# A change to a kernel

A Trainium2 kernel in Tile. Each change is traced through the code before it is run; then its result is given, and at the end why.

## The kernel

This version passes the check below. Parts that the changes do not touch are left out, as marked.

~~~python
# ... lines 1 to 3 stand in the diff
import concourse.tile as tile
from concourse import mybir
from concourse._compat import with_exitstack
from concourse.masks import make_identity
F32 = mybir.dt.float32
F32R = mybir.dt.float32r
AF = mybir.ActivationFunctionType
ALU = mybir.AluOpType
AX = mybir.AxisListType
PSUM = bass.MemoryType.PSUM
DRAM = bass.MemoryType.DRAM
P = 128
T = 512
GROUP = 8
HEADS = 8
D = 32
QUAD = 4
KG = HEADS * D // P
EPS = 1e-5
def group_norm_scales(nc, small, psum, tag, stats, gmat, eps_t):
    out = []
    for k in range(stats.shape[1]):
        mv = small.tile([P, 2], F32, name="gn_mv")
        nc.vector.bn_aggr(mv, stats[:, k, :, :].rearrange("p a s -> p (a s)"))
        ps = psum.tile([P, T], F32, name="gn_mean_ps", tag=tag)
        nc.tensor.matmul(ps[:, 0:1], lhsT=gmat, rhs=mv[:, 0:1], start=True, stop=True)
        sc = small.tile([P, 2], F32, name="gn_sc", bufs=4)
        nc.vector.tensor_copy(sc[:, 0:1], ps[:, 0:1])
        d = small.tile([P, 1], F32, name="gn_d")
        nc.vector.tensor_sub(d, mv[:, 0:1], sc[:, 0:1])
        e = small.tile([P, 1], F32, name="gn_e")
        nc.vector.scalar_tensor_tensor(e, d, d, mv[:, 1:2], ALU.mult, ALU.add)
        ps2 = psum.tile([P, T], F32, name="gn_var_ps", tag=tag)
        nc.tensor.matmul(ps2[:, 0:1], lhsT=gmat, rhs=e, start=True, stop=True)
        sd = small.tile([P, 1], F32, name="gn_sd")
        nc.scalar.activation(sd, ps2[:, 0:1], AF.Sqrt, bias=eps_t)
        nc.vector.reciprocal(sc[:, 1:2], sd)
        out.append(sc)
    return out
class Slots:
    def __init__(self):
        self.now = 0
        self.waiting = []
    def start(self, slot, gen):
        self.waiting.append([slot, gen])
    def run(self):
        for entry in list(self.waiting):
            if entry[0] <= self.now:
                try:
                    entry[0] = self.now + (next(entry[1]) or 1)
# ... lines 54 to 64 stand in the diff
    KD = DI // P
    R = w["W_dtT"].shape[0]
    NP = w["W_xpT"].shape[1]
    N = (NP - R) // 2
    HID = w["W1T"].shape[1]
# ... lines 70 to 91 stand in the diff
        return t
    def load_vec(name, src, k):
        t = wp.tile([P, k], F32, name=name)
        nc.sync.dma_start(t, src.rearrange("(k p) -> p k", p=P))
        return t
    gamma = load_vec("gamma", w["gamma"], KC)
    beta = load_vec("beta", w["beta"], KC)
    w_in = load_rows("w_in", w["W_inT"], KC)
    conv_w = wp.tile([P, KD, TAPS], F32, name="conv_w")
    nc.sync.dma_start(conv_w, w["conv_w"].rearrange("(k p) o t -> p k (o t)", p=P))
    conv_b = load_vec("conv_b", w["conv_b"], KD)
    w_xp = load_rows("w_xp", w["W_xpT"], KD)
    b_dt = load_vec("b_dt", w["b_dt"], KD)
# ... lines 105 to 111 stand in the diff
    b_1 = load_vec("b_1", w["b1"], KH)
    w_2 = load_rows("w_2", w["W2T"], KH)
    b_2 = load_vec("b_2", w["b2"], KC)
# ... lines 115 to 453 stand in the diff
        self.v = pool.tile([groups, P, L // P, P], F32, name="v_dram")
        self.x = pool.tile([groups, P, L], F32, name="x_dram")
    def image(self, b):
        return self.x[b * KG : (b + 1) * KG].rearrange("g c t -> (g c) t")
def load_stack(nc, dst, src, which):
    src = src.rearrange("s c h t -> s c (h t)")
    dst = dst.rearrange("p h t -> p (h t)").bitcast(F32)
    for i in range(2):
        if which:
            nc.sync.dma_start(dst[2 * i * D : 2 * (i + 1) * D, :], src.rearrange("s c x -> (s c) x"))
        else:
            for j in range(2):
                nc.sync.dma_start(dst[(2 * i + j) * D : (2 * i + j + 1) * D, :], src[i])
@with_exitstack
def attention_block(ctx, tc, b, stats, consts, w, out, scratch, range_t):
    nc = tc.nc
    ident, gmat, _, eps_t = consts
    C, L = out.shape
    KC = C // P
    NT = L // T
# ... lines 474 to 476 left out
    wp = ctx.enter_context(tc.tile_pool(name=f"l1w{b}", bufs=1))
    ps_s = ctx.enter_context(tc.tile_pool(name=f"l1pss{b}", bufs=2, space=PSUM))
    ps_a = ctx.enter_context(tc.tile_pool(name=f"l1psa{b}", bufs=1, space=PSUM))
    ps_2 = ctx.enter_context(tc.tile_pool(name=f"l1ps2{b}", bufs=1, space=PSUM))
    ps_o = ctx.enter_context(tc.tile_pool(name=f"l1pso{b}", bufs=1, space=PSUM))
# ... lines 482 to 486 left out
    p1 = ctx.enter_context(tc.tile_pool(name=f"l1p1{b}", bufs=1))
    p2 = ctx.enter_context(tc.tile_pool(name=f"l1p2{b}", bufs=2))
    kp = ctx.enter_context(tc.tile_pool(name=f"l1k{b}", bufs=NT + 1))
    ep = ctx.enter_context(tc.tile_pool(name=f"l1e{b}", bufs=6))
    keys = {}
# ... lines 492 to 503 left out
        with tc.tile_pool(name=f"l1p{b}", bufs=2) as pp:
# ... lines 505 to 528 left out
                halves = pp.tile([P, 2, KC, T], F32R, name="halves")
# ... lines 530 to 573 left out
    tiles = {}
# ... lines 575 to 601 left out
    def values(s):
        i, c = divmod(s, NC)
        g = i // NT
        if c == 0:
            tiles[i].po = ps_o.tile([P, T], F32, name="po")
        for h in range(4):
            nc.tensor.matmul(
                tiles[i].po[h * D : (h + 1) * D, :],
                lhsT=v[:, c, g * P + h * D : g * P + (h + 1) * D],
                rhs=todo[s].e[h // 2][:, h % 2, :],
                start=(c == 0),
                stop=(c == NC - 1),
            )
        del todo[s]
# ... lines 616 to 620 left out
            tile_.acc = ps_a.tile([P, 2, T], F32, name="acc")
# ... lines 622 to 625 left out
        acc, acc_p = tile_.acc, tile_.acc_p
# ... lines 627 to 642 left out
        acc = p1.tile([P, 3, T], F32, name="acc_sb")
        nc.vector.tensor_copy(acc[:, 0:2, :], d.acc)
        nc.vector.tensor_add(acc[:, 2, :], d.acc_2, d.acc_p[:, 0, :])
        po = p1.tile([P, T], F32, name="po_sb")
# ... lines 647 to 650 left out
        ps = ps_2.tile([P, T], F32, name="sums_ps", tag="a2")
# ... lines 652 to 657 left out
        nc.scalar.activation(res, res, AF.Identity, bias=b_qkv[:, 2 * KC + g : 2 * KC + g + 1])
        yield
        at = b * KG * NT + i
# ... lines 661 to 671 left out
    with tc.manual_schedule():
        logits(0)
        s = 0
        while s <= S or side.waiting:
# ... lines 676 to 698 left out
    ps = ctx.enter_context(tc.tile_pool(name="range_ps", bufs=1, space=PSUM))
# ... lines 700 to 714 left out
def attention_any_range(ctx, tc, consts, w, out, scratch):
    nc = tc.nc
    ident = consts[0]
    groups, _, L = scratch.x.shape
    B, C, _ = out.shape
    NT = L // T
# ... lines 721 to 723 left out
    p1 = ctx.enter_context(tc.tile_pool(name="g1", bufs=1))
    p2 = ctx.enter_context(tc.tile_pool(name="g2", bufs=2))
    ps = ctx.enter_context(tc.tile_pool(name="gps", bufs=2, space=PSUM))
# ... lines 727 to 731 left out
    with tc.For_i(0, groups, 1) as g:
# ... lines 733 to 737 left out
        bias = p1.tile([P, 1], F32, name="g_bias")
        nc.vector.tensor_copy(bias, bv.rearrange("p b g -> p (b g)")[:, bass.ds(g, 1)])
        with tc.For_i(0, NT, 1) as t:
# ... lines 741 to 745 left out
            for h in range(4):
# ... lines 747 to 764 left out
                po = ps.tile([2 * D, T], F32, name="g_po", bufs=1)
# ... lines 766 to 773 left out
                r = p2.tile([D, T], F32, name="g_r")
                nc.vector.reciprocal(r, po[D : 2 * D, :])
                nc.vector.tensor_mul(o[h * D : (h + 1) * D, :], po[0:D, :], r)
            nc.vector.scalar_tensor_tensor(o, o, bias, x, ALU.add, ALU.add)
            nc.sync.dma_start(out[bass.ds(g, 1), :, bass.ds(t * T, T)].rearrange("o c t -> (o c) t"), o)
@with_exitstack
def conv_preact_kernel(ctx: ExitStack, tc: tile.TileContext, x: bass.AP, w: dict, out: bass.AP):
    nc = tc.nc
    B, C, L = x.shape
    KC = C // P
    NT = L // T
    const = ctx.enter_context(tc.tile_pool(name="const", bufs=1))
    ident = const.tile([P, P], F32, name="ident")
    make_identity(nc, ident)
    gmat = const.tile([P, P], F32, name="gmat")
    nc.sync.dma_start(gmat, w["group_mean"])
    lnmat = const.tile([P, P], F32, name="lnmat")
    nc.vector.memset(lnmat, 1.0 / C)
    eps_t = const.tile([P, 1], F32, name="eps_t")
    nc.vector.memset(eps_t, EPS)
# ... lines 794 to 810 stand in the diff
def kernel(**inputs):
    import concourse.bacc as bacc
    import numpy as np
    from concourse.bass_utils import run_bass_kernel_spmd
    given = {n: np.asarray(a) for n, a in inputs.items()}
    B, C, H, W = given["x"].shape
    arrays = {"x": given["x"].reshape(B, C, H * W)}
    for name in ("gamma", "beta", "conv_w", "conv_b", "b_dt", "D", "b1", "b2"):
        arrays[name] = given[f"L0_conv_{name}"]
    for name in ("W_in", "W_xp", "W_dt", "W_out", "W1", "W2"):
        arrays[f"{name}T"] = given[f"L0_conv_{name}"].T
    arrays["qkv_wT"] = given["L1_conv_qkv_w"].T
    arrays["qkv_b"] = given["L1_conv_qkv_b"]
    qkv = np.arange(3 * C).reshape(3 * KG, 4, D)
    qkv[: 2 * KG] = qkv[: 2 * KG].transpose(0, 2, 1).reshape(2 * KG, 4, D)
    for name in ("qkv_wT", "qkv_b"):
        arrays[name] = arrays[name][..., qkv.reshape(-1)]
    arrays["group_mean"] = np.kron(np.eye(P // GROUP), np.ones((GROUP, GROUP))).astype(np.float32) / GROUP
    A_log = given["L0_conv_A_log"]
    R, (DI, N) = given["L0_conv_W_dt"].shape[1], A_log.shape
    arrays["A_log"] = A_log.reshape(-1, P // QUAD, QUAD, N // QUAD, QUAD).transpose(1, 4, 0, 2, 3).reshape(P, -1)
    arrays["sum4"] = np.kron(np.eye(P // QUAD), np.ones((QUAD, 1))).astype(np.float32)
    order = np.arange(P).reshape(P // QUAD, QUAD).T.reshape(-1)
# ... lines 834 to 837 left out
    pick = np.zeros((64 + R + 2 * N, N // QUAD, P // QUAD, QUAD), np.float32)
# ... lines 839 to 852 left out
~~~

## The check

Each version is built for the chip and then run in the instruction-level simulator with its race detector on. The run must end, and the outputs must be finite and agree with the reference within bounds. A version can fail by a data race, a semaphore race, a deadlock, NaN or inf, wrong values, a read of memory that it has not written, or a refusal by the build. The simulator fills memory that was never written with NaN and refuses most reads of bytes that still belong to an earlier tile. Tile gives a tile its slot at its first write; tiles of one tag take their slots in the order in which the code first writes them, while other ready work may be reordered; a deadlock over slots is found when the kernel is built.

## Change 1, to the kernel above

~~~diff
--- before.py
+++ after.py
@@ -1,3 +1,4 @@
+import heapq
 import math
 from contextlib import ExitStack
 import concourse.bass as bass
@@ -54,11 +55,148 @@
                 except StopIteration:
                     self.waiting.remove(entry)
         self.now += 1
+class Ring:
+    def __init__(self, pool, shape, name, bufs, dtype=F32, free=False):
+        self.make = lambda: pool.tile(shape, dtype, name=name, tag=name, bufs=bufs)
+        self.bufs, self.free = bufs, free
+        self.asked = 0
+        self.given = []
+class Buf:
+    def __init__(self, ring=None, parts=1, tile=None):
+        self.ring, self.parts, self.tile = ring, parts, tile
+        self.left, self.free, self.given = 0, 0.0, False
+    def __getitem__(self, part):
+        return (self, part)
+class Plan:
+    HANDOVER = 0.2
+    TABLE = 1.3
+    TABLES = {"exp": "natural_log_exp_and_others", "gelu": "gelu_and_others", "silu": "silu_and_others"}
+    class Task:
+        pass
+    def __init__(self, nc):
+        self.nc = nc
+        self.tasks = []
+        self.writer, self.readers = {}, {}
+    @staticmethod
+    def keys(items):
+        for item in items:
+            if isinstance(item, Buf):
+                for part in range(item.parts):
+                    yield item, part
+            else:
+                yield item
+    def add(self, engine, due, cost, emit, reads=(), writes=(), tables=(), lands=0.0):
+        task = Plan.Task()
+        task.engine, task.due, task.cost, task.emit = engine, due, cost, emit
+        task.tables, task.lands, task.at = tables, lands, len(self.tasks)
+        deps = set()
+        reads, writes = list(self.keys(reads)), list(self.keys(writes))
+        for key in reads:
+            deps.add(self.writer.get(key))
+        for key in writes:
+            deps.add(self.writer.get(key))
+            deps.update(self.readers.get(key, ()))
+        for key in reads:
+            self.readers.setdefault(key, []).append(task)
+        for key in writes:
+            self.writer[key], self.readers[key] = task, []
+        deps -= {None, task}
+        task.deps, task.behind = len(deps), []
+        task.ready, task.start = 0.0, None
+        for dep in deps:
+            dep.behind.append(task)
+        task.bufs = list({id(b): b for b, _ in reads + writes}.values())
+        for buf in task.bufs:
+            if buf.ring and not buf.left:
+                buf.turn = buf.ring.asked
+                buf.ring.asked += 1
+            buf.left += 1
+        self.tasks.append(task)
+    def room(self, task, now):
+        for buf in task.bufs:
+            ring = buf.ring
+            if not ring or buf.given:
+                continue
+            if not ring.free and len(ring.given) < buf.turn:
+                return False
+            if len(ring.given) >= ring.bufs:
+                old = ring.given[-ring.bufs]
+                if old.left or old.free > now:
+                    return False
+        return True
+    def order(self):
+        waiting = {}
+        for task in self.tasks:
+            waiting.setdefault(task.engine, [])
+            if not task.deps:
+                waiting[task.engine].append(task)
+        free = dict.fromkeys(waiting, 0.0)
+        times, now = [0.0], 0.0
+        table = None
+        out = []
+        dues = sorted(self.tasks, key=lambda task: task.due)
+        oldest = 0
+        while len(out) < len(self.tasks):
+            now = heapq.heappop(times)
+            while times and times[0] <= now:
+                heapq.heappop(times)
+            for engine, tasks in waiting.items():
+                if free[engine] > now:
+                    continue
+                while dues[oldest].start is not None and oldest + 1 < len(dues):
+                    oldest += 1
+                best = None
+                for task in tasks:
+                    if task.ready <= now and task.due <= dues[oldest].due + HORIZON:
+                        rank = (task.due + (SWITCH if task.tables and table not in task.tables else 0), task.at)
+                        if (best is None or rank < best[0]) and self.room(task, now):
+                            best = rank, task
+                if best is None:
+                    continue
+                task = best[1]
+                tasks.remove(task)
+                out.append(task)
+                task.table = None
+                end = now + task.cost
+                if task.tables and table not in task.tables:
+                    table = task.table = task.tables[0]
+                    end += self.TABLE
+                task.start = now
+                free[engine] = end
+                done = end + task.lands
+                heapq.heappush(times, end)
+                heapq.heappush(times, now)
+                task.new = [buf for buf in task.bufs if buf.ring and not buf.given]
+                for buf in task.new:
+                    buf.ring.given.append(buf)
+                    buf.given = True
+                for buf in task.bufs:
+                    buf.left -= 1
+                    buf.free = max(buf.free, done + self.HANDOVER)
+                    if not buf.left:
+                        heapq.heappush(times, buf.free)
+                for other in task.behind:
+                    other.deps -= 1
+                    other.ready = max(other.ready, done + (0 if other.engine == engine else self.HANDOVER))
+                    if not other.deps:
+                        waiting[other.engine].append(other)
+                        heapq.heappush(times, other.ready)
+        return out
+    def issue(self):
+        for task in self.order():
+            if task.table:
+                self.nc.scalar.preload_act_table_set(self.TABLES[task.table])
+            for buf in task.new:
+                buf.tile = buf.ring.make()
+            task.emit()
+SWITCH = 2
+HORIZON = 24
 @with_exitstack
-def mamba_block(ctx, tc, b, x, stats_in, stats_out, consts, w, out):
+def mamba_stage(ctx, tc, xs, stats_out, consts, w, outs):
     nc = tc.nc
     ident, gmat, lnmat, eps_t = consts
-    C, L = x.shape
+    IMAGES = len(xs)
+    C, L = xs[0].shape
     KC = C // P
     NT = L // T
     DI = w["conv_w"].shape[0]
@@ -70,22 +208,47 @@
     KH = HID // P
     TAPS = w["conv_w"].shape[2]
     HALO = TAPS - 1
-    PAIRS = KD // 2
     NQ = N // QUAD
+    PQ = P // QUAD
     LOW = 64
     NS = LOW + NP
-    wp = ctx.enter_context(tc.tile_pool(name=f"l0w{b}", bufs=1))
-    p1 = ctx.enter_context(tc.tile_pool(name=f"l0p1{b}", bufs=1))
-    p2 = ctx.enter_context(tc.tile_pool(name=f"l0p2{b}", bufs=2))
-    p3 = ctx.enter_context(tc.tile_pool(name=f"l0p3{b}", bufs=3))
-    rowp = ctx.enter_context(tc.tile_pool(name=f"l0r{b}", bufs=NQ))
-    drp = ctx.enter_context(tc.tile_pool(name=f"l0dr{b}", bufs=2, space=DRAM))
-    ps_y = ctx.enter_context(tc.tile_pool(name=f"l0psy{b}", bufs=1, space=PSUM))
-    ps_d = ctx.enter_context(tc.tile_pool(name=f"l0psd{b}", bufs=1, space=PSUM))
-    ps_a = ctx.enter_context(tc.tile_pool(name=f"l0psa{b}", bufs=2, space=PSUM))
-    ps_bn = ctx.enter_context(tc.tile_pool(name=f"l0psbn{b}", bufs=1, space=PSUM))
-    ps_f = ctx.enter_context(tc.tile_pool(name=f"l0psf{b}", bufs=2, space=PSUM))
-    ps_b = ctx.enter_context(tc.tile_pool(name=f"l0psb{b}", bufs=1, space=PSUM))
+    wp = ctx.enter_context(tc.tile_pool(name="l0w", bufs=1))
+    sb = ctx.enter_context(tc.tile_pool(name="l0s", bufs=2))
+    dr = ctx.enter_context(tc.tile_pool(name="l0d", bufs=2, space=DRAM))
+    ps = ctx.enter_context(tc.tile_pool(name="l0ps", bufs=2, space=PSUM))
+    def ring(name, bufs, n=1, pool=None, rows=P, dtype=F32, free=False):
+        return Ring(pool or sb, [rows, T] if n == 1 else [rows, n, T], name, bufs, dtype, free)
+    mm = ring("mm", 3, pool=ps, free=True)
+    r_yn, r_u, r_z = ring("yn", 3, KC), ring("u", KD + 1), ring("z", KD)
+    r_xm = Ring(sb, [P, HALO + T], "xm", 3)
+    r_tmp = ring("tmp", 3, free=True)
+    r_lw, r_dt = ring("lw", 2), ring("dt", 2)
+    r_dtr, r_dtur = ring("dt_rep", 4, 2), ring("dtu_rep", 4, 2)
+    r_b, r_c = ring("b", NQ), ring("c", NQ)
+    r_da0, r_da1 = ring("da0", 3), ring("da1", 2, pool=ps)
+    r_bn, r_dbu1 = ring("bn", 2, pool=ps), ring("dbu1", 3)
+    r_h, r_y = ring("h", 5, 2), ring("y", 1, pool=ps)
+    r_proj, r_bc = ring("proj", 2, rows=NS, dtype=F32R), ring("bc", 1, rows=NP)
+    r_hid, r_xb = ring("hid", 1, KH), ring("x_back", 1, KC)
+    r_gn = Ring(sb, [P, 8], "gn", 2)
+    plan = Plan(nc)
+    add = plan.add
+    def image_tile(x, t):
+        return x.rearrange("(k p) l -> p k l", p=P)[:, :, bass.ts(t, T)]
+    stats_in = [wp.tile([P, KC, NT, nc.vector.BN_STATS_DIM], F32, name=f"stats_in{b}") for b in range(IMAGES)]
+    stats_bufs = [Buf(parts=KC * NT, tile=s) for s in stats_in]
+    def first(b, t, due):
+        xt = Buf(r_h)
+        add("SP", due, 0.8, lambda: nc.sync.dma_start(xt.tile, image_tile(xs[b], t)), [], [xt], lands=3.0)
+        for k in range(KC):
+            add(
+                "DVE",
+                due,
+                0.7,
+                lambda k=k: nc.vector.bn_stats(stats_in[b][:, k, t, :], xt.tile[:, k, :]),
+                [xt],
+                [stats_bufs[b][k * NT + t]],
+            )
     def load_rows(name, src, k):
         t = wp.tile([P, k, src.shape[1]], F32, name=name)
         nc.sync.dma_start(t, src.rearrange("(k p) f -> p k f", p=P))
@@ -105,7 +268,7 @@
     d_vec = load_vec("d_vec", w["D"], KD)
     neg_a = wp.tile([P, KD, QUAD, NQ], F32, name="neg_a")
     nc.sync.dma_start(neg_a, w["A_log"].rearrange("p (k j q) -> p k j q", k=KD, j=QUAD))
-    sum4 = wp.tile([P, P // QUAD], F32, name="sum4")
+    sum4 = wp.tile([P, PQ], F32, name="sum4")
     nc.sync.dma_start(sum4, w["sum4"])
     w_out = load_rows("w_out", w["W_outT"], KD)
     w_1 = load_rows("w_1", w["W1T"], KC)
@@ -115,339 +278,328 @@
     nc.scalar.activation(neg_a, neg_a, AF.Exp)
     nc.vector.tensor_scalar_mul(neg_a, neg_a, -1.0)
     diag_d = wp.tile([P, KD, P], F32, name="diag_d")
-    perm = p1.tile([P, P], F32, name="perm", tag="bc")
+    perm = r_yn.make()[:, 0, 0:P]
     nc.sync.dma_start(perm, w["perm"])
     for k in range(KD):
         nc.vector.tensor_scalar_mul(diag_d[:, k, :], perm, d_vec[:, k : k + 1])
-    nc.vector.tensor_scalar_mul(conv_w, conv_w, 0.5)
-    nc.vector.tensor_scalar_mul(conv_b, conv_b, 0.5)
-    nc.vector.tensor_scalar_mul(w_out, w_out, 0.5)
+    taps = wp.tile([P, KD, TAPS, P], F32, name="taps")
+    for k in range(KD):
+        for j in range(TAPS):
+            nc.vector.tensor_scalar_mul(taps[:, k, j, :], ident, conv_w[:, k, j : j + 1])
     w_dt = wp.tile([NS, 2, DI], F32R, name="w_dt")
     nc.gpsimd.memset(w_dt.bitcast(F32), 0.0)
-    w_dt32 = p1.tile([R, DI], F32, name="w_dt32", tag="x_back")
+    pick = wp.tile([NS, NQ, P], F32R, name="pick")
+    w_dt32 = r_yn.make()[:R, 0, :]
     nc.sync.dma_start(w_dt32, w["W_dtT"])
     for row in (0, LOW):
         rows = slice(row, row + R)
         nc.vector.tensor_copy(w_dt[rows, 0, :], w_dt32)
         nc.vector.tensor_sub(w_dt[rows, 1, :], w_dt32, w_dt[rows, 0, :].bitcast(F32))
-    pick32 = p1.tile([NS, NQ, P], F32, name="pick32", tag="hid")
-    nc.sync.dma_start(pick32, w["pick"].rearrange("r (q p) -> r q p", p=P))
-    pick = wp.tile([NS, NQ, P], F32R, name="pick")
-    nc.vector.tensor_copy(pick, pick32)
-    state = wp.tile([P, KD, QUAD, NQ], F32, name="state")
+    pick32 = r_yn.make()[:NS, 0, :]
+    nc.sync.dma_start(pick32, w["pick"])
+    nc.vector.tensor_copy(pick.rearrange("r q p -> r (q p)"), pick32)
+    for _ in range(r_proj.bufs):
+        nc.gpsimd.memset(r_proj.make().bitcast(F32), 0.0)
+    state = wp.tile([P, IMAGES, KD, QUAD, NQ], F32, name="state")
     nc.vector.memset(state, 0.0)
-    halo = wp.tile([P, KD, HALO], F32, name="halo")
+    halo = wp.tile([P, IMAGES, KD, HALO], F32, name="halo")
     nc.vector.memset(halo, 0.0)
-    projs = []
-    for i in range(2):
-        t = wp.tile([NS, T], F32R, name=f"projs{i}")
-        nc.gpsimd.memset(t.bitcast(F32), 0.0)
-        projs.append(t)
-    gn = group_norm_scales(nc, p2, ps_f, "mm", stats_in, gmat, eps_t)
-    gn_bias = []
-    for k in range(KC):
-        t = wp.tile([P, 1], F32, name=f"gn_bias{k}")
-        nc.vector.scalar_tensor_tensor(t, gn[k][:, 0:1], -1.0, gn[k][:, 1:2], ALU.mult, ALU.mult)
-        gn_bias.append(t)
+    state_buf = Buf(parts=IMAGES * KD * QUAD * NQ, tile=state)
+    halo_buf = Buf(parts=IMAGES * KD, tile=halo)
+    scales = wp.tile([P, IMAGES, KC, 2], F32, name="scales")
+    scales_buf = Buf(parts=IMAGES * KC, tile=scales)
     def matmul(out, pairs):
         for i, (lhsT, rhs) in enumerate(pairs):
             nc.tensor.matmul(out, lhsT=lhsT, rhs=rhs, start=(i == 0), stop=(i == len(pairs) - 1))
-    def mm_tile(pool):
-        return pool.tile([P, T], F32, name="mm", tag="mm")
-    def image_tile(x, t):
-        return x.rearrange("(k p) l -> p k l", p=P)[:, :, bass.ts(t, T)]
+    def group_norm(b, k, due):
+        s = Buf(r_gn)
+        p1, p2 = Buf(mm), Buf(mm)
+        out = scales_buf[b * KC + k]
+        def aggregate():
+            nc.vector.bn_aggr(s.tile[:, 0:2], stats_in[b][:, k, :, :].rearrange("p a s -> p (a s)"))
+        def spread():
+            nc.vector.tensor_copy(s.tile[:, 2:3], p1.tile[:, 0:1])
+            nc.vector.tensor_sub(s.tile[:, 3:4], s.tile[:, 0:1], s.tile[:, 2:3])
+            nc.vector.scalar_tensor_tensor(
+                s.tile[:, 4:5], s.tile[:, 3:4], s.tile[:, 3:4], s.tile[:, 1:2], ALU.mult, ALU.add
+            )
+        def root():
+            nc.scalar.activation(s.tile[:, 5:6], p2.tile[:, 0:1], AF.Ln, bias=eps_t)
+            nc.scalar.activation(scales[:, b, k, 1:2], s.tile[:, 5:6], AF.Exp, scale=-0.5)
+        def shift():
+            nc.vector.scalar_tensor_tensor(
+                scales[:, b, k, 0:1], s.tile[:, 2:3], -1.0, scales[:, b, k, 1:2], ALU.mult, ALU.mult
+            )
+        add("DVE", due, 0.4, aggregate, [stats_bufs[b][k * NT + t] for t in range(NT)], [s])
+        add("PE", due, 0.4, lambda: matmul(p1.tile[:, 0:1], [(gmat, s.tile[:, 0:1])]), [s], [p1])
+        add("DVE", due, 0.6, spread, [p1], [s])
+        add("PE", due, 0.4, lambda: matmul(p2.tile[:, 0:1], [(gmat, s.tile[:, 4:5])]), [s], [p2])
+        add("ACT", due, 0.6, root, [p2], [s, out], ("exp",))
+        add("DVE", due, 0.2, shift, [s], [out])
     class Tile:
-        def __init__(self):
-            self.b, self.c, self.dt_rep, self.dtu_rep = [], [], {}, {}
+        pass
+    tiles = [Tile() for _ in range(IMAGES * NT)]
+    STEPS = KD * NQ * 2
+    def front(i):
+        b, t = divmod(i, NT)
+        d = tiles[i]
+        due = i * STEPS
+        yn = d.yn = Buf(r_yn, KC)
+        def norm(k):
+            y = yn.tile[:, k, :]
+            nc.scalar.activation(y, y, AF.Identity, bias=scales[:, b, k, 0:1], scale=scales[:, b, k, 1:2])
+        add("SP", due - 46, 0.8, lambda: nc.sync.dma_start(yn.tile, image_tile(xs[b], t)), [], [yn], lands=4.0)
+        for k in range(KC):
+            add("ACT", due - 41, 0.75, lambda k=k: norm(k), [yn[k], scales_buf[b * KC + k]], [yn[k]])
+        mean = Buf(mm)
+        add("PE", due - 40, 1.8, lambda: matmul(mean.tile, [(lnmat, yn.tile[:, k, :]) for k in range(KC)]), [yn], [mean])
+        sq = [Buf(r_tmp) for _ in range(KC)]
+        var = Buf(mm)
+        for k in range(KC):
+            def centre(k=k):
+                nc.vector.tensor_sub(yn.tile[:, k, :], yn.tile[:, k, :], mean.tile)
+            add("DVE", due - 39, 0.7, centre, [mean], [yn[k]])
+            square = lambda k=k: nc.scalar.activation(sq[k].tile, yn.tile[:, k, :], AF.Square)
+            add("ACT", due - 38, 0.65, square, [yn[k]], [sq[k], var] if k == 0 else [sq[k]])
+        def rstd():
+            nc.scalar.activation(var.tile, var.tile, AF.Ln, bias=eps_t)
+            nc.scalar.activation(var.tile, var.tile, AF.Exp, scale=-0.5)
+        add("PE", due - 37, 1.9, lambda: matmul(var.tile, [(lnmat, s.tile) for s in sq]), sq, [var])
+        add("ACT", due - 36, 1.25, rstd, [], [var], ("exp",))
+        for k in range(KC):
+            def scale(k=k):
+                y = yn.tile[:, k, :]
+                nc.vector.scalar_tensor_tensor(y, y, gamma[:, k : k + 1], var.tile, ALU.mult, ALU.mult)
+            def shift(k=k):
+                y = yn.tile[:, k, :]
+                nc.scalar.activation(y, y, AF.Identity, bias=beta[:, k : k + 1])
+            add("DVE", due - 35, 0.75, scale, [var], [yn[k]])
+            add("ACT", due - 34, 0.75, shift, [], [yn[k]])
+        d.u = [Buf(r_u) for _ in range(KD)]
+        for k in range(KD):
+            conv(d, b, k, due - 33 + 4 * k)
+        pp, bc = Buf(mm), Buf(r_bc)
+        proj = d.proj = Buf(r_proj)
+        d.bc = Buf(parts=1)
+        def project():
+            matmul(pp.tile[:NP, :], [(w_xp[:, k, :], d.u[k].tile) for k in range(KD)])
+        def halves():
+            nc.vector.tensor_sub(proj.tile[LOW:NS, :], pp.tile[:NP, :], proj.tile[:NP, :].bitcast(F32))
+        def store_bc():
+            d.bc.tile = dr.tile([2 * N, T], F32, name="bc_dram")
+            nc.sync.dma_start(d.bc.tile, bc.tile[R:NP, :])
+        add("PE", due - 14, 3.6, project, d.u, [pp, proj, bc])
+        add("ACT", due - 13, 0.6, lambda: nc.scalar.copy(proj.tile[:NP, :], pp.tile[:NP, :]), [pp], [proj])
+        add("ACT", due - 13, 0.6, lambda: nc.scalar.copy(bc.tile, pp.tile[:NP, :]), [pp], [bc])
+        add("SP", due - 12, 0.8, store_bc, [bc], [d.bc], lands=2.0)
+        add("DVE", due - 12, 0.7, halves, [pp, proj], [proj])
+        d.dt, d.dtu = [None] * KD, [None] * KD
+        for k in range(KD):
+            softplus(d, k, due - 12 + 3 * k + (4 if k else 0))
+    def conv(d, b, k, due):
+        px, pc, xm = Buf(mm), Buf(mm), Buf(r_xm, 2)
+        h = halo_buf[b * KD + k]
+        def project():
+            matmul(px.tile, [(w_in[:, c, bass.ts(k, P)], d.yn.tile[:, c, :]) for c in range(KC)])
+        def convolve():
+            matmul(pc.tile, [(taps[:, k, j, :], xm.tile[:, j : j + T]) for j in range(TAPS)])
+        def silu():
+            nc.scalar.activation(d.u[k].tile, pc.tile, AF.Silu, bias=conv_b[:, k : k + 1])
+        add("PE", due, 1.8, project, [d.yn], [px, xm])
+        add("POOL", due, 0.2, lambda: nc.gpsimd.tensor_copy(xm.tile[:, 0:HALO], halo[:, b, k, :]), [h], [xm[0]])
+        add("ACT", due + 1, 0.6, lambda: nc.scalar.copy(xm.tile[:, HALO:], px.tile), [px], [xm[1]])
+        add("POOL", due + 2, 0.2, lambda: nc.gpsimd.tensor_copy(halo[:, b, k, :], xm.tile[:, T:]), [xm], [h])
+        add("PE", due + 2, 3.6, convolve, [xm], [pc, d.u[k]])
+        add("ACT", due + 4, 0.6, silu, [pc], [d.u[k]], ("silu",))
+    def softplus(d, k, due):
+        pd, dt, lw, w1 = Buf(mm), Buf(r_dt), Buf(r_lw), Buf(r_tmp)
+        bias = b_dt[:, k : k + 1]
+        d.dt[k], d.dtu[k] = Buf(), Buf()
+        def exps():
+            nc.scalar.activation(dt.tile, pd.tile, AF.Relu, bias=bias)
+            nc.scalar.activation(pd.tile, pd.tile, AF.Abs, bias=bias)
+            nc.scalar.activation(pd.tile, pd.tile, AF.Exp, scale=-1.0)
+        def logs():
+            nc.scalar.activation(lw.tile, pd.tile, AF.Ln, bias=1.0)
+            nc.scalar.activation(w1.tile, pd.tile, AF.Identity, bias=1.0)
+        def rest():
+            nc.vector.scalar_tensor_tensor(w1.tile, w1.tile, -1.0, pd.tile, ALU.add, ALU.subtract)
+        def store(buf, src, name):
+            buf.tile = dr.tile([P, T], F32, name=name, bufs=2 * KD)
+            nc.sync.dma_start(buf.tile, src.tile)
+        add("PE", due, 0.8, lambda: matmul(pd.tile, [(w_dt[:, i, bass.ts(k, P)], d.proj.tile) for i in range(2)]), [d.proj], [pd, dt, lw])
+        add("ACT", due + 1, 1.95, exps, [], [pd, dt], ("exp",))
+        add("ACT", due + 1, 1.2, logs, [pd], [lw, w1], ("exp",))
+        add("DVE", due + 2, 0.7, rest, [pd], [w1])
+        add("POOL", due + 3, 1.27, lambda: nc.gpsimd.tensor_sub(lw.tile, lw.tile, w1.tile), [w1], [lw])
+        add("POOL", due + 3, 1.27, lambda: nc.gpsimd.tensor_add(dt.tile, dt.tile, lw.tile), [lw], [dt])
+        add("SP", due + 3.5, 0.8, lambda: store(d.dt[k], dt, "dt_dram"), [dt], [d.dt[k]], lands=2.0)
+        add("POOL", due + 3.5, 1.27, lambda: nc.gpsimd.tensor_mul(lw.tile, dt.tile, d.u[k].tile), [dt, d.u[k]], [lw])
+        add("SP", due + 4, 0.8, lambda: store(d.dtu[k], lw, "dtu_dram"), [lw], [d.dtu[k]], lands=2.0)
+    def gate(d, k, due):
+        pz, z = Buf(mm), Buf(r_z)
+        d.z.append(z)
+        def project():
+            matmul(pz.tile, [(w_in[:, c, bass.ds(DI + k * P, P)], d.yn.tile[:, c, :]) for c in range(KC)])
+        add("PE", due, 1.8, project, [d.yn], [pz, z])
+        add("ACT", due + 1, 0.6, lambda: nc.scalar.activation(z.tile, pz.tile, AF.Silu), [pz], [z], ("silu",))
+    def back(i):
+        b, t = divmod(i, NT)
+        d = tiles[i]
+        due = (i + 1) * STEPS + 3
+        yn = d.yn
+        for m in range(KC):
+            po = Buf(mm)
+            def project(k, po=po, m=m):
+                nc.tensor.matmul(
+                    po.tile, lhsT=w_out[:, k, bass.ts(m, P)], rhs=d.z[k].tile, start=(k == 0), stop=(k == KD - 1)
+                )
+            for k in range(0, KD, 2):
+                reads = d.z if k == 0 else d.z[k : k + 2]
+                add("PE", due + 2 * m, 1.9, lambda k=k, project=project: (project(k), project(k + 1)), reads, [po])
+            add(
+                "DVE",
+                due + 2 * m + 1,
+                0.7,
+                lambda m=m, po=po: nc.vector.tensor_add(yn.tile[:, m, :], yn.tile[:, m, :], po.tile),
+                [po],
+                [yn[m]],
+            )
+        hid = Buf(r_hid, KH)
+        xt = Buf(r_xb, KC)
+        add("SP", due + 6, 0.8, lambda: nc.sync.dma_start(xt.tile, image_tile(xs[b], t)), [], [xt], lands=4.0)
+        for f in range(KH):
+            ph = Buf(mm)
+            def up(f=f, ph=ph):
+                matmul(ph.tile, [(w_1[:, c, bass.ts(f, P)], yn.tile[:, c, :]) for c in range(KC)])
+            def gelu(f=f, ph=ph):
+                nc.scalar.activation(hid.tile[:, f, :], ph.tile, AF.Gelu, bias=b_1[:, f : f + 1])
+            add("PE", due + 5 + 1.5 * f, 1.9, up, [yn], [ph, hid] if f == 0 else [ph])
+            add("ACT", due + 6 + 1.5 * f, 0.7, gelu, [ph], [hid[f]], ("gelu",))
+        for m in range(KC):
+            acc = Buf(mm)
+            def down(f, acc=acc, m=m):
+                if f == 0:
+                    nc.tensor.matmul(acc.tile, lhsT=ident, rhs=yn.tile[:, m, :], start=True, stop=False)
+                for f in (f, f + 1):
+                    nc.tensor.matmul(
+                        acc.tile, lhsT=w_2[:, f, bass.ts(m, P)], rhs=hid.tile[:, f, :], start=False, stop=(f == KH - 1)
+                    )
+            for f in range(0, KH, 2):
+                reads = [hid, yn[m]] if f == 0 else [hid[f], hid[f + 1]]
+                add("PE", due + 19 + 4 * m + f / 2, 2.7 if f == 0 else 1.8, lambda f=f, down=down: down(f), reads, [acc])
+            def end(m=m, acc=acc):
+                x = xt.tile[:, m, :]
+                nc.vector.scalar_tensor_tensor(x, acc.tile, b_2[:, m : m + 1], x, ALU.add, ALU.add)
+                nc.vector.bn_stats(stats_out[b][:, m, t, :], x)
+            add("DVE", due + 24 + 4 * m, 1.45, end, [acc], [xt[m]])
+        add("SP", due + 29, 0.8, lambda: nc.sync.dma_start(image_tile(outs[b], t), xt.tile), [xt], [], lands=3.0)
     class Step:
-        def __init__(self):
-            self.da = [None, None]
-    tiles = [Tile() for _ in range(NT)]
-    LEAD_STEPS, LEAD = 4, 6
-    def front(t):
-        d = tiles[t]
-        yn = d.yn = p3.tile([P, KC, T], F32, name="yn")
-        nc.sync.dma_start(yn, image_tile(x, t))
-        yield 3
-        for k in range(KC):
-            nc.scalar.activation(
-                yn[:, k, :], yn[:, k, :], AF.Identity, bias=gn_bias[k], scale=gn[k][:, 1:2]
-            )
-        yield
-        mean = mm_tile(ps_f)
-        matmul(mean, [(lnmat, yn[:, k, :]) for k in range(KC)])
-        yield
-        for k in range(KC):
-            nc.vector.tensor_sub(yn[:, k, :], yn[:, k, :], mean)
-        yield
-        sq = [p3.tile([P, T], F32, name="sq", tag="th", bufs=4) for _ in range(KC)]
-        for k in range(KC):
-            nc.scalar.activation(sq[k], yn[:, k, :], AF.Square)
-        yield 3
-        var = mm_tile(ps_f)
-        matmul(var, [(lnmat, sq[k]) for k in range(KC)])
-        nc.scalar.preload_act_table_set("natural_log_exp_and_others")
-        nc.scalar.activation(var, var, AF.Ln, bias=eps_t)
-        nc.scalar.activation(var, var, AF.Exp, scale=-0.5)
-        yield
-        for k in range(KC):
-            nc.vector.scalar_tensor_tensor(
-                yn[:, k, :], yn[:, k, :], gamma[:, k : k + 1], var, ALU.mult, ALU.mult
-            )
-        yield
-        for k in range(KC):
-            nc.scalar.activation(yn[:, k, :], yn[:, k, :], AF.Identity, bias=beta[:, k : k + 1])
-        yield
-        u = d.u = [p3.tile([P, 2, T], F32, name="u") for _ in range(PAIRS)]
-        parts = Slots()
-        for k, at in enumerate((0, 2, 5, 7)):
-            parts.start(at, conv(d, k))
-        while parts.waiting:
-            parts.run()
-            yield
-        pp = mm_tile(ps_f)
-        for k in range(KD):
-            nc.tensor.matmul(
-                pp[:NP, :], lhsT=w_xp[:, k, :], rhs=u[k // 2][:, k % 2, :], start=(k == 0), stop=(k == KD - 1)
-            )
-            if k == 1:
-                yield
-        proj = d.proj = projs[t % 2]
-        nc.scalar.copy(proj[:NP, :], pp[:NP, :])
-        bc = p1.tile([NP, T], F32, name="bc")
-        nc.scalar.copy(bc, pp[:NP, :])
-        d.bc = drp.tile([2 * N, T], F32, name="bc_dram")
-        nc.sync.dma_start(d.bc, bc[R:NP, :])
-        yield
-        nc.vector.tensor_sub(proj[LOW:NS, :], pp[:NP, :], proj[:NP, :].bitcast(F32))
-        yield
-        d.dt, d.dtu = [], []
-        parts = Slots()
-        for k in range(KD):
-            parts.start(2 * k, softplus(d, k))
-        while parts.waiting:
-            parts.run()
-            yield
-    def conv(d, k):
-        px = mm_tile(ps_f)
-        matmul(px, [(w_in[:, c, bass.ts(k, P)], d.yn[:, c, :]) for c in range(KC)])
-        xm = p3.tile([P, HALO + T], F32, name="xm")
-        nc.gpsimd.tensor_copy(xm[:, 0:HALO], halo[:, k, :])
-        nc.scalar.copy(xm[:, HALO:], px)
-        nc.scalar.activation(px, px, AF.Identity, bias=conv_b[:, k : k + 1], scale=conv_w[:, k, HALO : HALO + 1])
-        yield
-        nc.gpsimd.tensor_copy(halo[:, k, :], xm[:, T:])
-        for j in range(HALO):
-            nc.vector.scalar_tensor_tensor(px, xm[:, j : j + T], conv_w[:, k, j : j + 1], px, ALU.mult, ALU.add)
-            if j == 0:
-                yield
-        yield
-        th = p3.tile([P, T], F32, name="th", tag="th", bufs=4)
-        nc.scalar.activation(th, px, AF.Tanh)
-        yield
-        nc.vector.scalar_tensor_tensor(d.u[k // 2][:, k % 2, :], th, 1.0, px, ALU.add, ALU.mult)
-    def softplus(d, k):
-        pd = mm_tile(ps_f)
-        matmul(pd, [(w_dt[:, i, bass.ts(k, P)], d.proj) for i in range(2)])
-        bias = b_dt[:, k : k + 1]
-        dt = p2.tile([P, T], F32, name="dt")
-        if k == 0:
-            nc.scalar.preload_act_table_set("natural_log_exp_and_others")
-        nc.scalar.activation(dt, pd, AF.Relu, bias=bias)
-        nc.scalar.activation(pd, pd, AF.Abs, bias=bias)
-        nc.scalar.activation(pd, pd, AF.Exp, scale=-1.0)
-        lw = p2.tile([P, T], F32, name="sp_l")
-        nc.scalar.activation(lw, pd, AF.Ln, bias=1.0)
-        w1 = p3.tile([P, T], F32, name="sp_w", tag="th", bufs=4)
-        nc.scalar.activation(w1, pd, AF.Identity, bias=1.0)
-        yield 2
-        nc.vector.scalar_tensor_tensor(w1, w1, -1.0, pd, ALU.add, ALU.subtract)
-        yield
-        nc.gpsimd.tensor_sub(lw, lw, w1)
-        nc.gpsimd.tensor_add(dt, dt, lw)
-        d.dt.append(drp.tile([P, T], F32, name="dt_dram", bufs=2 * KD))
-        nc.sync.dma_start(d.dt[k], dt)
-        dtu = p2.tile([P, T], F32, name="dtu")
-        nc.gpsimd.tensor_mul(dtu, dt, d.u[k // 2][:, k % 2, :])
-        d.dtu.append(drp.tile([P, T], F32, name="dtu_dram", bufs=2 * KD))
-        nc.sync.dma_start(d.dtu[k], dtu)
-    def gate(d, k):
-        d.z.append(p2.tile([P, T], F32, name="z", bufs=KD + 1))
-        pz = mm_tile(ps_b)
-        matmul(pz, [(w_in[:, c, bass.ds(DI + k * P, P)], d.yn[:, c, :]) for c in range(KC)])
-        th = p3.tile([P, T], F32, name="th_z", tag="th", bufs=4)
-        nc.scalar.activation(th, pz, AF.Tanh, scale=0.5)
-        yield
-        nc.vector.scalar_tensor_tensor(d.z[k], th, 1.0, pz, ALU.add, ALU.mult)
-    def back(t):
-        d = tiles[t]
-        yn, z = d.yn, d.z
-        for m in range(KC):
-            po = mm_tile(ps_b)
-            for k in range(KD):
-                nc.tensor.matmul(
-                    po,
-                    lhsT=w_out[:, k, bass.ts(m, P)],
-                    rhs=z[k],
-                    start=(k == 0),
-                    stop=(k == KD - 1),
-                )
-                if k % 2:
-                    yield
-            nc.vector.tensor_add(yn[:, m, :], yn[:, m, :], po)
-            yield
-        hid = p1.tile([P, KH, T], F32, name="hid")
-        xt = p1.tile([P, KC, T], F32, name="x_back")
-        nc.sync.dma_start(xt, image_tile(x, t))
-        for f in range(KH):
-            ph = mm_tile(ps_b)
-            matmul(ph, [(w_1[:, c, bass.ts(f, P)], yn[:, c, :]) for c in range(KC)])
-            nc.scalar.activation(hid[:, f, :], ph, AF.Gelu, bias=b_1[:, f : f + 1])
-            yield 3 if f == 1 else 1
-        nc.gpsimd.tensor_add(xt, xt, yn)
-        yield 5
-        for m in range(KC):
-            acc = mm_tile((ps_b, ps_f)[m])
-            for f in range(KH):
-                nc.tensor.matmul(
-                    acc, lhsT=w_2[:, f, bass.ts(m, P)], rhs=hid[:, f, :], start=(f == 0), stop=(f == KH - 1)
-                )
-                if f % 2:
-                    yield
-            slots.start(slots.now + 1, finish(t, xt, acc, m))
-    def finish(t, xt, acc, m):
-        nc.vector.scalar_tensor_tensor(xt[:, m, :], acc, b_2[:, m : m + 1], xt[:, m, :], ALU.add, ALU.add)
-        nc.vector.bn_stats(stats_out[:, m, t, :], xt[:, m, :])
-        if m == KC - 1:
-            nc.sync.dma_start(image_tile(out, t), xt)
-        yield
-    STEPS = KD * NQ * 2
-    LAG = 3
-    BUSY = (4, 10, 15, 21, 24, 26, 28, 30)
+        pass
     steps = {}
     def where(g):
-        t, r = divmod(g, STEPS)
+        i, r = divmod(g, STEPS)
         k, r = divmod(r, NQ * 2)
-        return t, k, r // 2, r % 2 * 2
+        return i, k, r // 2, r % 2 * 2
     def pooled(g):
-        return g % STEPS not in BUSY
-    def load_row(t, name, qd, at):
-        row = rowp.tile([P, T], F32, name=name)
-        src = tiles[t].bc[at + qd * QUAD : at + (qd + 1) * QUAD, :]
-        nc.sync.dma_start(row, src.partition_broadcast(P // QUAD))
+        return g % 4 != 3
+    def load_rep(g, name, src, ring_):
+        i, k, _, quarter = where(g)
+        rep = Buf(ring_, 2)
+        def load():
+            rows = src.tile.rearrange("(c j) t -> c (j t)", j=QUAD)[:, quarter * T : (quarter + 2) * T]
+            nc.sync.dma_start(rep.tile, rows.unsqueeze(1).to_broadcast([PQ, QUAD, 2 * T]))
+        add("SP", g - 7, 0.8, load, [src], [rep], lands=4.5)
+        return rep
+    def load_row(g, ring_, at):
+        i, _, qd, _ = where(g)
+        row = Buf(ring_)
+        def load():
+            src = tiles[i].bc.tile[at + qd * QUAD : at + (qd + 1) * QUAD, :]
+            nc.sync.dma_start(row.tile, src.partition_broadcast(PQ))
+        add("SP", g - 5, 0.8, load, [tiles[i].bc], [row], lands=4.0)
         return row
-    def load_rep(src, name, quarter, bufs):
-        rep = p2.tile([P, 2, T], F32, name=name, bufs=bufs)
-        rows = src.rearrange("(c j) t -> c (j t)", j=QUAD)[:, quarter * T : (quarter + 2) * T]
-        nc.sync.dma_start(rep, rows.unsqueeze(1).to_broadcast([P // QUAD, QUAD, 2 * T]))
-        return rep
-    def loads(s):
-        t, k, qd, quarter = where(s + 6)
-        if qd == 0 and t < NT:
-            d = tiles[t]
-            d.dtu_rep[k, quarter] = load_rep(d.dtu[k], "dtu_rep", quarter, 4)
-            d.dt_rep[k, quarter] = load_rep(d.dt[k], "dt_rep", quarter, 4)
-        for ahead, rows, at in ((6, "b", 0), (4, "c", N)):
-            t, k, qd, quarter = where(s + ahead)
-            if k == 0 and quarter == 0 and t < NT:
-                getattr(tiles[t], rows).append(load_row(t, rows, qd, at))
-    def broadcast_b(g):
-        t, k, qd, quarter = where(g)
+    def step(g):
+        i, k, qd, quarter = where(g)
+        b = i // NT
+        d = tiles[i]
+        s = steps[g] = Step()
+        if qd == 0:
+            d.dtu_rep[quarter] = load_rep(g, "dtu_rep", d.dtu[k], r_dtur)
+            d.dt_rep[quarter] = load_rep(g, "dt_rep", d.dt[k], r_dtr)
+        if k == 0 and quarter == 0:
+            d.b.append(load_row(g, r_b, 0))
+            d.c.append(load_row(g, r_c, N))
+        dt, dtu, rows_b, rows_c = d.dt_rep[quarter], d.dtu_rep[quarter], d.b[qd], d.c[qd]
+        states = [((b * KD + k) * QUAD + quarter + j) * NQ + qd for j in range(2)]
+        da = [Buf(r_da0), Buf(r_da1)]
+        bn, dbu1 = Buf(r_bn), Buf(r_dbu1)
+        h = s.h = Buf(r_h, 2)
+        def decay(j):
+            scale = neg_a[:, k, quarter + j, qd : qd + 1]
+            nc.scalar.activation(da[j].tile, dt.tile[:, j, :], AF.Exp, scale=scale)
+        def broadcast_b():
+            matmul(bn.tile, [(pick[:, qd, :], d.proj.tile)])
+        def times_b(engine, out, j, rows):
+            engine.tensor_mul(out.tile, dtu.tile[:, j, :], rows.tile)
+        def scan(j):
+            dbu = dbu1 if j else bn
+            initial = state[:, b, k, quarter + j, qd : qd + 1]
+            nc.vector.tensor_tensor_scan(h.tile[:, j, :], da[j].tile, dbu.tile, initial, ALU.mult, ALU.add)
+        def keep():
+            nc.scalar.copy(state[:, b, k, quarter : quarter + 2, qd : qd + 1], h.tile[:, :, T - 1 : T])
+        def times_c():
+            nc.gpsimd.tensor_tensor(h.tile, h.tile, rows_c.tile.unsqueeze(1).to_broadcast([P, 2, T]), ALU.mult)
+        for j in range(2):
+            add("ACT", g - 6 + j, 0.71, lambda j=j: decay(j), [dt[j]], [da[j]], ("exp",))
+        add("PE", g - 6, 0.4, broadcast_b, [d.proj], [bn])
+        if pooled(g):
+            add("POOL", g - 6, 1.27, lambda: times_b(nc.gpsimd, dbu1, 1, rows_b), [dtu[1], rows_b], [dbu1])
+        else:
+            add("DVE", g, 0.7, lambda: times_b(nc.vector, dbu1, 1, bn), [dtu[1], bn], [dbu1])
+        add("DVE", g, 0.7, lambda: times_b(nc.vector, bn, 0, bn), [dtu[0]], [bn])
+        for j, dbu in ((1, dbu1), (0, bn)):
+            add("DVE", g, 1.27, lambda j=j: scan(j), [da[j], dbu, state_buf[states[j]]], [h[j]])
+        add("ACT", g - 6, 0.25, keep, [h], [state_buf[at] for at in states])
+        add("POOL", g - 4, 2.36, times_c, [rows_c], [h])
         if quarter == 0:
-            bn = ps_bn.tile([P, T], F32, name="bn")
-            nc.tensor.matmul(bn, lhsT=pick[:, qd, :], rhs=tiles[t].proj, start=True, stop=True)
-            tiles[t].bn = bn
-    def decay(g, j):
-        t, k, qd, quarter = where(g)
-        da = (ps_a if j else p2).tile([P, T], F32, name=f"da{j}", **({} if j else {"bufs": 3}))
-        scale = neg_a[:, k, quarter + j, qd : qd + 1]
-        nc.scalar.activation(da, tiles[t].dt_rep[k, quarter][:, j, :], AF.Exp, scale=scale)
-        steps[g].da[j] = da
-    def times_b(g):
-        t, k, qd, quarter = where(g)
-        s = steps[g]
-        s.dbu1 = p3.tile([P, T], F32, name="dbu1")
-        if pooled(g):
-            nc.gpsimd.tensor_mul(s.dbu1, tiles[t].dtu_rep[k, quarter][:, 1, :], tiles[t].b[qd])
-    def scan(g):
-        t, k, qd, quarter = where(g)
-        s = steps[g]
-        d = tiles[t]
-        dtu = d.dtu_rep[k, quarter]
-        dbu0 = ps_d.tile([P, T], F32, name="dbu0")
-        if not pooled(g):
-            nc.vector.tensor_mul(s.dbu1, dtu[:, 1, :], d.bn)
-        nc.vector.tensor_mul(dbu0, dtu[:, 0, :], d.bn)
-        h = s.h = p3.tile([P, 2, T], F32, name="h", bufs=LAG + 2)
-        for j, dbu in ((1, s.dbu1), (0, dbu0)):
-            initial = state[:, k, quarter + j, qd : qd + 1]
-            nc.vector.tensor_tensor_scan(h[:, j, :], s.da[j], dbu, initial, ALU.mult, ALU.add)
-    def times_c(g):
-        t, k, qd, quarter = where(g)
-        h = steps[g].h
-        nc.gpsimd.tensor_copy(state[:, k, quarter : quarter + 2, qd : qd + 1], h[:, :, T - 1 : T])
-        nc.gpsimd.tensor_tensor(h, h, tiles[t].c[qd].unsqueeze(1).to_broadcast([P, 2, T]), ALU.mult)
-    def add_up(g):
-        t, k, qd, quarter = where(g)
-        d = tiles[t]
+            return
         if qd == 0:
-            d.y = ps_y.tile([P, T], F32, name="y")
-            nc.tensor.matmul(d.y, lhsT=diag_d[:, k, :], rhs=d.u[k // 2][:, k % 2, :], start=True, stop=False)
-        for j in range(QUAD):
-            nc.tensor.matmul(
-                d.y[j * (P // QUAD) : (j + 1) * (P // QUAD), :],
-                lhsT=sum4,
-                rhs=steps[g + j // 2].h[:, j % 2, :],
-                start=False,
-                stop=(qd == NQ - 1),
-            )
+            d.y = Buf(r_y)
+        y = d.y
+        pair = [steps.pop(g - 1), steps.pop(g)]
+        def add_up():
+            if qd == 0:
+                nc.tensor.matmul(y.tile, lhsT=diag_d[:, k, :], rhs=d.u[k].tile, start=True, stop=False)
+            for j in range(QUAD):
+                nc.tensor.matmul(
+                    y.tile[j * PQ : (j + 1) * PQ, :],
+                    lhsT=sum4,
+                    rhs=pair[j // 2].h.tile[:, j % 2, :],
+                    start=False,
+                    stop=(qd == NQ - 1),
+                )
+        add("PE", g - 3, 1.9 if qd == 0 else 1.1, add_up, [s.h for s in pair] + ([d.u[k]] if qd == 0 else []), [y])
         if qd == NQ - 1:
-            slots.start(slots.now, times_z(d, k))
-        del steps[g], steps[g + 1]
-    def times_z(d, k):
-        nc.vector.tensor_mul(d.z[k], d.y, d.z[k])
-        yield
-    slots = Slots()
+            add("DVE", g + 2.5, 0.7, lambda: nc.vector.tensor_mul(d.z[k].tile, y.tile, d.z[k].tile), [y], [d.z[k]])
+    for b in range(IMAGES):
+        for t in range(NT):
+            first(b, t, -60 + 10 * b)
+    for b in range(IMAGES):
+        for k in range(KC):
+            group_norm(b, k, -48 + 10 * b)
+    front(0)
+    for i, d in enumerate(tiles):
+        d.z, d.b, d.c, d.dt_rep, d.dtu_rep = [], [], [], {}, {}
+        if i + 1 < len(tiles):
+            front(i + 1)
+        for k in range(KD):
+            gate(d, k, i * STEPS + 8 * k - 1)
+            for g in range(NQ * 2):
+                step(i * STEPS + k * NQ * 2 + g)
+        back(i)
     with tc.manual_schedule():
-        for _ in front(0):
-            pass
-        G = NT * STEPS
-        def ahead(g):
-            loads(g)
-            if 0 <= g + 2 < G:
-                steps[g + 2] = Step()
-                decay(g + 2, 0)
-                times_b(g + 2)
-        for g in range(-6, 0):
-            ahead(g)
-            if 0 <= g + 2:
-                decay(g + 2, 1)
-        broadcast_b(0)
-        for t in range(NT):
-            d = tiles[t]
-            d.z = []
-            for k, at in enumerate((1, 11, 19, 22)):
-                slots.start(t * STEPS + at, gate(d, k))
-            slots.start((t + 1) * STEPS + 3, back(t))
-            if t + 1 < NT:
-                gen = front(t + 1)
-                if t == 0:
-                    for _ in range(LEAD_STEPS):
-                        next(gen)
-                slots.start(t * STEPS - (LEAD if t > 0 else 0), gen)
-        while slots.waiting or slots.now <= G + LAG:
-            g = slots.now
-            if g < G:
-                ahead(g)
-                scan(g)
-                times_c(g)
-            slots.run()
-            if g + 2 < G:
-                decay(g + 2, 1)
-            if g + 1 < G:
-                broadcast_b(g + 1)
-            if g % 2 and LAG <= g < G + LAG:
-                add_up(g - LAG)
+        plan.issue()
 class Scratch:
     def __init__(self, pool, groups, L):
         self.qk = pool.tile([groups, 2, L // T, 2, D, 4, T], F32, name="qk_dram")
@@ -794,17 +946,10 @@
     consts = (ident, gmat, lnmat, eps_t)
     scratch = Scratch(ctx.enter_context(tc.tile_pool(name="scratch", bufs=1, space=DRAM)), B * KG, L)
     range_t = const.tile([P, 2, B * KG * NT], F32, name="range_t")
+    stats1 = [const.tile([P, KC, NT, nc.vector.BN_STATS_DIM], F32, name=f"stats1{b}") for b in range(B)]
+    mamba_stage(tc, [x[b] for b in range(B)], stats1, consts, w, [scratch.image(b) for b in range(B)])
     for b in range(B):
-        stats0 = const.tile([P, KC, NT, nc.vector.BN_STATS_DIM], F32, name=f"stats0{b}")
-        stats1 = const.tile([P, KC, NT, nc.vector.BN_STATS_DIM], F32, name=f"stats1{b}")
-        with tc.tile_pool(name=f"first{b}", bufs=4) as pool:
-            for t in range(NT):
-                xt = pool.tile([P, KC, T], F32, name="x_first")
-                nc.sync.dma_start(xt, x[b].rearrange("(k p) l -> p k l", p=P)[:, :, bass.ts(t, T)])
-                for k in range(KC):
-                    nc.vector.bn_stats(stats0[:, k, t, :], xt[:, k, :])
-        mamba_block(tc, b, x[b], stats0, stats1, consts, w, scratch.image(b))
-        attention_block(tc, b, stats1, consts, w, out[b], scratch, range_t)
+        attention_block(tc, b, stats1[b], consts, w, out[b], scratch, range_t)
     flag = out_of_range(tc, range_t)
     with tc.If(flag > 0):
         attention_any_range(tc, consts, w, out, scratch)
~~~

### Trace

1. Hunks in order.
- `import heapq`.
- New `Ring`, `Buf` and `Plan`, a build-time list scheduler. `mamba_block` becomes `mamba_stage` over all images.
- Pools `sb`, `dr`, `ps`. PSUM rings are `mm` 3, `da1` 2, `bn` 2, `y` 1. The SBUF rings are many. `first` loads x through ring `h`.
- `sum4` shape is renamed to `PQ`.
- Setup: `perm`, `w_dt32` and `pick32` come from `r_yn.make()`. New `taps`. The 0.5 scalings are dropped for Silu. `r_proj` slots are memset. `state` and `halo` gain an image axis, and the new `scales` has one. All stages become `add` tasks.
- The main kernel calls `mamba_stage` once, then attention per image.

2. PSUM count. Each ring tile is [128,512] fp32, one bank. 3+2+2+1 = 8 banks, which is all there are. The pools close with the exit stack of `mamba_stage`, before attention opens its own.

3. Shapes. C=256 gives KC=2. The old `enumerate((0, 2, 5, 7))` gives KD=4, so DI=512. `BUSY` up to 30 fits STEPS=32, so NQ=4 and N=16.
- `w_dt32 = r_yn.make()[:R, 0, :]` is [R,512], which matches DI.
- `pick32` is [NS,512], and NQ·P = 512.
- `xt = Buf(r_h)` is [P,2,T], which matches KC=2.
- The old offsets in `back` (up to 8 `up` steps before `due + 19`) suggest KH=8, but the line is not printed.

4. SBUF in KiB per partition, taking KH=8.
- Rings: yn 12, u 10, z 8, xm about 6.1, tmp 6, lw 4, dt 4, dt_rep 16, dtu_rep 16, b 8, c 8, da0 6, dbu1 6, h 20, proj 4, bc 2, hid 16, x_back 4. That makes about 156.
- Weights: w_in 8, w_xp under 1, w_out 4, w_1 8, w_2 8, diag_d 2, taps 8 (with TAPS=4), w_dt 4, pick 2, small tiles about 2. That makes about 47.
- Constants are about 2.
- The total is near 205 against about 208 usable. HID, TAPS, R, L and B are not printed, so the byte sum cannot be formed. This stays an open possibility.

5. Is ring `proj` written before it is read? The setup runs `nc.gpsimd.memset(r_proj.make().bitcast(F32), 0.0)` twice. Each `make()` calls `pool.tile(...)` and returns a new tile, and the loop drops it. Those two tiles have one writer and no reader, so their slots are released after the memset.

6. In `front(0)`, `proj = d.proj = Buf(r_proj)`. In `issue`, `buf.tile = buf.ring.make()` makes a third tile under tag `proj`, shape [NS,T]. Its writers are two:
- `nc.scalar.copy(proj.tile[:NP, :], pp.tile[:NP, :])` writes rows 0 to NP−1.
- `halves` writes `proj.tile[LOW:NS, :]`, rows 64 to 64+NP−1.

The `project` task lists `proj` among its writes only for the plan. Its `emit` writes `pp` alone.

7. Do the two writes cover the tile? NP = R+2N = R+32. The host line `pick = np.zeros((64 + R + 2 * N, ...` agrees with NS = 64+NP. R is not printed. A gap exists for any R below 32; with R = C/16 = 16, NP is 48 and rows 48 to 63 are left unwritten. The old code supports a gap: it memset the persistent `projs{i}` tiles, and the new code keeps a memset, which would be pointless with NP=64. The old tiles were the same tiles that were later read, so their zero rows belonged to them. The new zeros belong to discarded tiles.

8. Who reads the gap? In `softplus(d, 0)`, the matmul pairs are `(w_dt[:, i, bass.ts(k, P)], d.proj.tile)`, and `rhs` spans all NS partitions. `broadcast_b` does the same with `(pick[:, qd, :], d.proj.tile)`. Rows NP to 63 of the third tile sit in a slot last written by one of the memset tiles. The bytes are zero and the matching `w_dt` rows are zero, so the product would be right on the chip. The simulator refuses most reads of bytes that still belong to an earlier tile. The read comes at image 0, tile 0, k=0, on every schedule.

9. Can the planner stall before emission? An empty `times` would raise in `heappop` at build time. Turns are handed out in add order.
- Ring `h`: `first` takes turns 0 to 2·NT−1 at dues −60 and −50, both inside HORIZON=24 of the oldest task. Each slot frees after two `bn_stats`.
- Ring `u` has 5 slots. `front(1)` asks u0 at due 1 and gets the spare slot. Its u1 needs u0 of tile 0 finished by `add_up` at g=1, due −2. Its u3 (due 13) needs `add_up` at g=17, due 14. These dues stay within the horizon.
- Ring `mm` is `free` with 3 slots, and `room` tests only `given[-bufs]`. `conv` claims `[px, xm]` together, and `convolve` claims `[pc, d.u[k]]` together, so a bank is not held while waiting on `u`.
- `square` for k=0 claims both `sq[0]` and `var`. `sq[1]` needs one more `tmp` slot of 3.
- Ring `z` has 4 slots. `gate` of tile 1 at due 31 waits for the `back(0)` projection at due 35 and 37, and it claims `[pz, z]` jointly.

No cycle shows in these rings, though the full list was not run by hand.

10. Slot order under Tile. `var` is made at the square, but first written at its later matmul. Another `mm` tile may be written in between. At most three `mm` buffers are live in the plan's order, because each grant waits for `old.left` to reach 0. Tile's first-write order then finds a free slot. The setup uses three `yn` tiles whose readers all precede the plan.

11. Other reads.
- `s.tile` columns 0 to 5 are each written before use: aggregate, spread, then root.
- `xm` columns 0 to HALO−1 come from `halo` (memset), and the rest come from `px`.
- `bn`: the unpooled `dbu1` product reads `bn` before the in-place `times_b(nc.vector, bn, 0, bn)`, and the plan's reader list orders them. Each has one PSUM input address. The scan for j=0 takes `da0` from SBUF and `bn` from PSUM. For j=1 it takes `da1` from PSUM and `dbu1` from SBUF.
- The Pool tasks touch only SBUF tiles.

12. Arithmetic. Silu with the unscaled `conv_w` and `conv_b` equals the old tanh form on half values. The gate's Silu removes the need for the halved `w_out`. The `ident` matmul with `start=True` replaces the removed `tensor_add(xt, xt, yn)`. `exp(-0.5·ln(var+eps))` replaces sqrt and reciprocal.

13. Weighing. The read of `proj` rows NP to 63 under a fresh tile is met on every schedule, at the first `softplus` matmul, provided R is below 32. An SBUF overflow or a planner stall would come earlier, at build, but each is only possible and the printed lines do not show either. The forecast is that the build goes through and the simulator refuses the stale read of `proj`.

Verdict before the run: it reads memory that it has not written, or goes out of bounds (chance of passing: 7 in 100).

### Result

The version read memory that it had not written, or went out of bounds.

~~~text
RuntimeError: Attempt to read data for sbuf tensor proj_369 (id: 74) accessed memory that's potentially conflicting with
  - proj_158 (line 60, id: 37)
~~~

## Trying a fix

Steps 5 to 8 of the trace found this fault. The message's `proj_158`, made at line 60 in `self.make`, is a dropped memset tile; `proj_369` is the tile that `issue` made. The memset tiles can themselves be the ones used, so persistent `projs` serve.

~~~diff
--- before.py
+++ after.py
@@ -229,5 +229,5 @@
     r_bn, r_dbu1 = ring("bn", 2, pool=ps), ring("dbu1", 3)
     r_h, r_y = ring("h", 5, 2), ring("y", 1, pool=ps)
-    r_proj, r_bc = ring("proj", 2, rows=NS, dtype=F32R), ring("bc", 1, rows=NP)
+    r_bc = ring("bc", 1, rows=NP)
     r_hid, r_xb = ring("hid", 1, KH), ring("x_back", 1, KC)
     r_gn = Ring(sb, [P, 8], "gn", 2)
@@ -299,6 +299,9 @@
     nc.sync.dma_start(pick32, w["pick"])
     nc.vector.tensor_copy(pick.rearrange("r q p -> r (q p)"), pick32)
-    for _ in range(r_proj.bufs):
-        nc.gpsimd.memset(r_proj.make().bitcast(F32), 0.0)
+    projs = []
+    for i in range(2):
+        t = wp.tile([NS, T], F32R, name=f"projs{i}")
+        nc.gpsimd.memset(t.bitcast(F32), 0.0)
+        projs.append(Buf(tile=t))
     state = wp.tile([P, IMAGES, KD, QUAD, NQ], F32, name="state")
     nc.vector.memset(state, 0.0)
@@ -380,5 +383,5 @@
             conv(d, b, k, due - 33 + 4 * k)
         pp, bc = Buf(mm), Buf(r_bc)
-        proj = d.proj = Buf(r_proj)
+        proj = d.proj = projs[i % 2]
         d.bc = Buf(parts=1)
         def project():
~~~

Rows that no copy writes now keep zeros of the same tile. Two 2 KiB buffers replace two ring slots, so space is unchanged. `front(i + 2)` is added after every step of tile i, so its `project` task depends on all earlier readers through `writer` and `readers`, and these dependencies cannot form a cycle. The risk is a second fault later in the run, beyond the first `softplus`; none shows in the printed lines. Chance of passing: 86 in 100.

The patched version passed the check.

The run confirms that the refused read is gone and that no second fault appears in the simulator; the patched version was not run on a chip. The patch is a cure: the zeroed tiles are the tiles that the matmuls read. It gives up only the ring's turns for `proj`, keeps two buffers, and needs no other printed place mended. All three hunks take out `r_proj` or a use of it, and none was tested apart from the others.

## Why change 1 failed

The deciding rule is the simulator's, stated with the check: most reads of bytes that still belong to an earlier tile are refused. Before the change, `projs.append(t)` kept each zeroed tile and `projs[t % 2]` handed it out. Harm on a chip is not settled: zero `w_dt` rows give a right product only if both slots hold finite bytes, and the code does not show that the two dropped tiles took different slots.

The trace in hindsight. Steps 5 to 8 decided it, and the run bears them out. Against the printed code, step 3 is wrong to call the offsets in `back` old: `due + 19` stands only in the new `back`, and by `due + 5 + 1.5 * f` ten `up` steps, not 8, could fall before it.

Step 7 guessed R = 16; the refusal supports a gap, hence R below 32. Step 4 guessed KH = 8 and TAPS = 4; its sums recount to about 156 and 47 KiB. Step 9 assumed two images. Step 8's "the product would be right on the chip" was not run and assumes that both slots were zeroed.

The simulator ran on the failing version, so its build passed: the SBUF doubt of step 4 and the planner doubt of step 9 did not come true there. The patched version passed as well, with the same planner and the same space for `proj`. The trace named no second fault, and the run showed none.

To carry over. When a persistent tile with pre-zeroed padding is turned into a ring of pool tiles, list the rows written under each new tile and compare them with the rows its readers span; a memset on an earlier tile of the tag does not count as a write to the new one.
